# A change to a kernel

A Trainium2 kernel in raw Bass. Each change is traced through the code before it is run; then its result is given, and at the end why.

## The inputs

From the reference program:

~~~python
kernel_name = 'mk_gnn_resnorm_d4_gnn_r8_b8c20f'
~~~

The reference program's inputs, by name, type and shape:

~~~text
x: float32 [6250, 128]
src: int32 [206250]
dst: int32 [206250]
edge_attr_64: float32 [206250, 64]
L0_gnn_W_gat: float32 [128, 128]
L0_gnn_att_src: float32 [4, 32]
L0_gnn_att_dst: float32 [4, 32]
L0_gnn_bias: float32 [128]
L0_gnn_W_skip: float32 [128, 128]
L1_gnn_W_l: float32 [128, 128]
L1_gnn_b_l: float32 [128]
L1_gnn_W_r: float32 [128, 128]
L2_gnn_W1: float32 [128, 32]
L2_gnn_b1: float32 [32]
L2_gnn_W2: float32 [32, 128]
L2_gnn_b2: float32 [128]
L3_gnn_W1: float32 [320, 128]
L3_gnn_b1: float32 [128]
L3_gnn_W2: float32 [128, 128]
L3_gnn_b2: float32 [128]
L3_gnn_Wg: float32 [256, 128]
L3_gnn_bg: float32 [128]
L3_gnn_Wt: float32 [256, 128]
L3_gnn_bt: float32 [128]
L3_gnn_gamma: float32 [128]
L3_gnn_beta: float32 [128]
~~~

## The kernel

This version passes the check below. Parts that the changes do not touch are left out, as marked.

~~~python
from contextlib import ExitStack
import concourse.bass as bass
from concourse import mybir
ALU = mybir.AluOpType
ACT = mybir.ActivationFunctionType
AX = mybir.AxisListType
F32 = mybir.dt.float32
BF16 = mybir.dt.bfloat16
I32 = mybir.dt.int32
P = 128
EPS = 1e-5
BIG = float(2.0 ** 100)
SLOPE = 0.2
NO_NODE = 20000
UNROLL = 32
# ... lines 16 to 21 stand in the diff
FINE = 256
LIN = 7
XW = 132
AW = 133
def gnn(nc, A, out):
    N, DF = A["x"].shape
    E = A["src"].shape[0]
    DE = A["edge_attr_64"].shape[1]
    H, C = A["att_src"].shape
    HID = A["L2_W1"].shape[1]
    G = -(-N // P)
    T = -(-E // P)
    FULL = N // P
    TAIL = N - FULL * P
    STEPS = -(-(T + G - 1) // UNROLL) * UNROLL
    BODIES = STEPS // UNROLL
    CH = STEPS // P
    HI = G
    AC = SUB * HI
# ... lines 41 to 45 left out
    LAST = E - P
# ... lines 47 to 49 left out
    assert AC <= 512 and ASTEPS >= T + SG + 1 and (G - 1) % 3 == 0 and T <= 2048
    def dram(name, shape, dt):
        return nc.dram_tensor(name, shape, dt).ap()
    dst_pad = dram("dst_pad", [TP, P], I32)
    src_pad = dram("src_pad", [TP, P], I32)
    src_steps = dram("src_steps", [P, STEPS], I32)
# ... lines 56 to 61 stand in the diff
    tab_y1 = dram("tab_y1", [G * P, HID], F32)
    tab_y2 = dram("tab_y2", [G * P, HID], F32)
    tab_ps = dram("tab_ps", [G * P, P], F32)
    with ExitStack() as ctx:
        def sb(name, shape, dt=F32):
            return ctx.enter_context(nc.sbuf_tensor(name, shape, dt))
        def sem(name):
            return ctx.enter_context(nc.semaphore(name))
        X = sb("X", [P, G, P])
        ACC = sb("ACC", [P, G, AW])
        region = sb("region", [P, G * (XW + 2 * P)])
        TA = region[:, 0:G * XW].rearrange("p (g c) -> p g c", g=G)
        TB = region[:, G * XW:G * (XW + P)].rearrange("p (g c) -> p g c", g=G)
        TC = region[:, G * (XW + P):].rearrange("p (g c) -> p g c", g=G)
        region16 = region[:].bitcast(BF16)
        parts = region16[:, 0:G * 3 * P]
        acols = region16[:, G * 3 * P:G * 3 * P + 3 * P // SUB * AC].rearrange("p (b c) -> p b c", b=3)
        node_ad = sb("node_ad", [P, G, 2 * H])
        node_as = sb("node_as", [P, G, H])
        node_max = sb("node_max", [P, G, H])
        stat = sb("stat", [P, 4, G])
        count = sb("count", [P, G])
# ... lines 84 to 103 stand in the diff
        cmp = setup[:, 2 * VCH * P:3 * VCH * P]
        dg = setup[:, 3 * VCH * P:4 * VCH * P].rearrange("p (c v) -> p c v", c=VCH)
        first_i = setup[0:1, 4 * VCH * P:4 * VCH * P + T].bitcast(I32)
        first = setup[0:1, 0:T]
        vcol = sb("vcol", [P, 2, VCH])
        sidx = sb("sidx", [P, 5, CH])
# ... lines 110 to 117 stand in the diff
        for room in (ACC[:].rearrange("p g a -> p (g a)").bitcast(BF16), region16):
            LO.append(room[:, 0:4 * P].rearrange("p (k c) -> p k c", k=4))
# ... lines 120 to 138 stand in the diff
        p_self = tc[:, 2 * ACH * P + G * H:2 * ACH * P + 2 * G * H].rearrange("p (g h) -> p g h", g=G)
        flat = got[:].rearrange("p r w -> p (r w)")
        stage = flat[:, 0:LIN * P].rearrange("p (j c) -> p j c", j=LIN)
        xT = flat[:, LIN * P:2 * LIN * P].rearrange("p (j c) -> p j c", j=LIN)
        PS = ctx.enter_context(nc.psum_tensor("PS", [P, 8, 512], F32))
        ps_flat = PS[:].rearrange("p b c -> p (b c)")
        lin_in = ps_flat[:, 0:LIN * P].rearrange("p (j c) -> p j c", j=LIN)
        lin_o = ps_flat[:, 1024:1024 + LIN * 2 * P].rearrange("p (j c) -> p j c", j=LIN)
        s_in = sem("inputs_landed")
# ... lines 148 to 160 left out
        s_steps = sem("step_tables_written")
# ... lines 162 to 164 left out
        s_slot = sem("gather_slot_free")
# ... lines 166 to 174 left out
        s_tabw = sem("table_written")
# ... lines 176 to 189 left out
        class Pass:
            def __init__(self, name):
                self.idx = [sem(f"{name}_indices_landed{i}") for i in range(UNROLL // QUARTER)]
                self.got = [sem(f"{name}_gathered{i}") for i in range(RING)]
                self.d = sem(f"{name}_onehot_ready")
                self.seg = sem(f"{name}_segment_sums_ready")
                self.done = sem(f"{name}_step_done")
        main, fall = Pass("edge"), Pass("fallback")
        s_d, s_seg, s_done = main.d, main.seg, main.done
# ... lines 199 to 202 left out
        s_dT = sem("onehot_transposed")
        s_dTc = sem("onehotT_stored")
        s_ex = sem("expanded")
# ... lines 206 to 219 stand in the diff
        ag16 = sb("ag16", [P, ACH], mybir.dt.int16)
        BATCHES = STEPS // BATCH
        IN_BODY = UNROLL // BATCH
        def free(ap, w):
            return ap.unsqueeze(2).to_broadcast([P, ap.shape[1], w])
        def across(ap, n):
            return ap.unsqueeze(1).to_broadcast([P, n, ap.shape[1]])
        def part_table(w):
            return parts[:, 0:G * 3 * w].rearrange("p (g k c) -> p g k c", g=G, k=3)
        def at_start(i, k, n):
# ... lines 230 to 235 stand in the diff
            for j in range(3):
                group(0, j)
            with eng.Fori(1, (G - 1) // 3) as i:
                for j in range(3):
                    group(i, j)
            group((G - 1) // 3, 0)
        def choose(eng, d, dense, general):
            reg = eng.alloc_register(f"most_edges{d}")
            eng.load([reg], flag_i[0:1, 0:1])
            most = eng.snap(reg, min_val=0, max_val=1 << 24)
# ... lines 246 to 251 left out
        def _(sp):
# ... lines 253 to 257 left out
            for pad, lst, f in ((dst_pad, A["dst"], 0), (src_pad, A["src"], 1)):
                pf = pad.rearrange("t p -> (t p)")
                body = (T - 1) * P
                sp.dma_start(pf[0:body].rearrange("(a b) -> a b", b=P), lst[0:body].rearrange("(a b) -> a b", b=P)).then_inc(s_pad, 16)
                sp.dma_start(pad[T - 1:TP, :], fill[0:TP - T + 1, f, :]).then_inc(s_pad1, 16)
# ... lines 263 to 267 left out
            for n, w in enumerate(("gatT", "skipT", "WlT", "WrT")):
                sp.dma_start(wts[:, n, :], A[w]).then_inc(s_in, 16)
            sp.dma_start(wts[:, 4, 0:HID], A["L2_W1"]).then_inc(s_in, 16)
            sp.dma_start(wts[0:HID, 5, :], A["L2_W2"]).then_inc(s_in, 16)
            sp.dma_start(wts[:, 6, :], A["L3_W1"][0:P]).then_inc(s_in, 16)
            sp.dma_start(wts[:, 7, :], A["L3_W1"][P:2 * P]).then_inc(s_in, 16)
            sp.dma_start(wts[:, 8, :], A["L3_W2"]).then_inc(s_in, 16)
            sp.dma_start(wts[:, 9, :], A["L3_Wg"][0:P]).then_inc(s_in, 16)
# ... lines 276 to 282 stand in the diff
                sp.dma_start(rows[:, n, 0:row.shape[0]], row.partition_broadcast(P)).then_inc(s_in, 16)
            sp.wait_ge(s_tix, 3)
            with nc.allow_non_contiguous_dma(reason="small tables"):
                sp.dma_start(group_steps.rearrange("a (c p) -> p (a c)", p=P), tile_i[:, 0, :]).then_inc(s_steps, 16)
                sp.dma_start(base_steps.rearrange("a (c p) -> p (a c)", p=P), tile_i[:, 2, :]).then_inc(s_steps, 16)
                sp.wait_ge(s_atix, 2)
                sp.dma_start(asteps.rearrange("a (c p) -> p (a c)", p=P), ag16[:, :]).then_inc(s_steps, 16)
# ... lines 290 to 297 stand in the diff
                sp.wait_ge(s_tabr, n)
                sp.dma_start(tab.rearrange("(g p) f -> p g f", p=P), view).then_inc(s_tabw, 16)
            def first_indices(S, p):
                if p:
                    sp.wait_ge(S.done, p * STEPS)
                for r in range(UNROLL // QUARTER):
                    sp.dma_start(idx[:, r * QUARTER:(r + 1) * QUARTER], src_steps[:, r * QUARTER:(r + 1) * QUARTER]).then_inc(S.idx[r], 16)
            def refresh(S, p, i, r):
                sp.wait_ge(S.done, i * UNROLL + (r + 1) * QUARTER)
                at = (i - p * BODIES + 1) * UNROLL + r * QUARTER
                sp.dma_start(idx[:, r * QUARTER:(r + 1) * QUARTER], src_steps[:, bass.ds(at, QUARTER)]).then_inc(S.idx[r], 16)
# ... lines 309 to 326 left out
            def column_body(p, i, peeled, last):
                part = ABODY[p] // (UNROLL // QUARTER)
                at, behind = (part - 1, 1) if p == 0 else (part // 2, 2)
# ... lines 330 to 349 left out
            def dense(d):
                def load(i, j):
                    n = d * G + 3 * i + j
                    if not (isinstance(i, int) and i == 0):
                        sp.wait_ge(s_dmm, n - 2)
                    at = (3 * i + j) * (P // SUB) + 1
                    sp.dma_start(acols[:, j, :].rearrange("p (g c) -> p g c", g=P // SUB), adj[:, bass.ds(at, P // SUB), :]).then_inc(s_aload[j], 16)
                sp.wait_ge(s_parts, d + 1)
                dense_groups(sp, load)
            for d, (tab, view) in enumerate(((tab_x, X[:, :, :]), (tab_y1, Y), (tab_y2, Y))):
                write_table(2 + d, tab, view)
                sp.wait_ge(s_tabw, 16 * (2 + d))
                if d == 0:
# ... lines 363 to 390 stand in the diff
            sp.wait_ge(s_out, 32)
        @block.gpsimd
        def _(pool):
            nc.gpsimd.memset(fill[:, 0, :], NO_NODE).then_inc(s_fill, 1)
            nc.gpsimd.memset(fill[:, 1, :], 0).then_inc(s_fill, 1)
            nc.gpsimd.memset(ident[:], 0.0).then_inc(s_pool, 1)
            exact = dict(allow_small_or_imprecise_dtypes=True)
            nc.gpsimd.iota(iota[:], [[1, P]], base=0, channel_multiplier=0, **exact).then_inc(s_iota, 1)
            nc.gpsimd.iota(iota16[:], [[1, AC]], base=0, channel_multiplier=0, **exact).then_inc(s_iota, 1)
            nc.gpsimd.iota(sidx[:, 0, 0:CH], [[P, CH]], base=0, channel_multiplier=1, **exact).then_inc(s_iota, 1)
            nc.gpsimd.iota(atile[:, 0, :], [[P, ACH]], base=0, channel_multiplier=1, **exact).then_inc(s_iota, 1)
            nc.gpsimd.iota(vcol[:, 0, :], [[SUB * P, VCH]], base=SUB, channel_multiplier=SUB, **exact).then_inc(s_iota, 1)
            nc.gpsimd.iota(srow, [[1, VCH * P]], base=1, channel_multiplier=0, **exact).then_inc(s_iota, 1)
# ... lines 404 to 408 left out
            def tile_gather(cc, index):
                for f, pad in enumerate((dst_pad, src_pad)):
                    if cc >= 2:
                        pool.wait_ge(s_tf, 2 * (cc - 2) + f + 1)
                    nc.gpsimd.indirect_dma_start(
                        out=tile_rows[:, cc % 2, f, :], out_offset=None, in_=pad,
                        in_offset=bass.IndirectOffsetOnAxis(ap=index, axis=0)).then_inc(s_trow[2 * (cc % 2) + f], 16)
# ... lines 416 to 420 left out
            def gathers(S, p, tab, w, written):
                pool.wait_ge(s_tabw, 16 * written)
                def body(i, first):
                    for k in range(UNROLL):
                        r = k // QUARTER
                        if k % QUARTER == 0:
                            pool.wait_ge(S.idx[r], i * 16 + 16)
                        if not (first and p == 0 and k < RING):
                            pool.wait_ge(S.done, i * UNROLL + k - RING + 1)
                        pool.sem_inc(s_slot, 1)
                        nc.gpsimd.indirect_dma_start(
                            out=got[:, k % RING, 0:w], out_offset=None, in_=tab,
                            in_offset=bass.IndirectOffsetOnAxis(ap=idx[:, k:k + 1], axis=0)).then_inc(S.got[k % RING], 16)
                body(p * BODIES, True)
                with pool.Fori(p * BODIES + 1, (p + 1) * BODIES) as i:
                    body(i, False)
            gathers(main, 0, tab_proj, XW, 1)
            gathers(main, 1, tab_proj, XW, 1)
            pool.wait_ge(s_flag, 1)
# ... lines 440 to 446 stand in the diff
            first = p * BODIES
            beside = ABODY[p] if sub else 0
            behind = eng is nc.scalar or (eng is nc.tensor and p == 1)
# ... lines 450 to 455 left out
            def body(i, peeled):
                for k in range(UNROLL):
                    if k % 16 == 0 and loads:
                        loads(i, k // 16)
                    if not behind:
                        adjacency(i, k)
                    for lag, fn in stages:
                        if k >= lag:
                            fn(i, k - lag)
                        elif not peeled:
                            fn(i - 1, k - lag + UNROLL)
                    if behind:
                        adjacency(i, k)
# ... lines 469 to 472 left out
            most = max(lag for lag, _ in stages)
# ... lines 474 to 479 left out
        def group_loader(eng, p, lag, name):
            regs = [eng.alloc_register(f"{name}{k}") for k in range(16)]
            def loads(i, n):
                eng.load(regs, gtab[0:1, bass.ds((i - p * BODIES) * UNROLL + 16 * n + 16 - lag, 16)])
            def group(k):
                return eng.snap(regs[(k + lag) % 16], min_val=0, max_val=G - 1)
            return loads, group, regs
        def small_loader(eng, p, name):
            regs = [eng.alloc_register(f"{name}{k}") for k in range(16)]
            def loads(i, n):
                eng.load(regs, atab[0:1, bass.ds(adjacency_step(p, i, 16 * n) + 16, 16)])
            def group(k):
                return eng.snap(regs[k % 16], min_val=0, max_val=SG)
# ... lines 493 to 498 left out
        LINEARS = (
# ... lines 500 to 511 left out
        def _(pe):
# ... lines 513 to 545 left out
            def segment_sum(S, w, rhs, ready, paired=False):
                base = BODIES if S is main else 0
                def fn(i, k):
                    ready(i, k)
                    if paired:
                        if k % 2 == 0 and not opens(1, i, k, 4):
                            pe.wait_ge(S.done, i * UNROLL + k - 2)
                    elif not opens(base // BODIES, i, k, 2):
                        pe.wait_ge(S.done, i * UNROLL + k - 1)
                    nc.tensor.matmul(sums_bank(k, w, paired), D[:, k % DRING, :], rhs(k), start=True, stop=True).then_inc(S.seg, 1)
                return fn
# ... lines 557 to 583 left out
                def fn(i, kb):
                    b = adjacency_step(p, i, kb)
                    g = small(kb)
                    pe.wait_ge(s_ahot, 2 * b + 2)
                    if not at_start(i, kb, 2):
                        pe.wait_ge(s_acp, b - 1)
                    nc.tensor.matmul(PS[:, bass.ds(((g + 1) & 3) + 2, 1), 0:AC].rearrange("p a c -> p (a c)"), zero16[:], KEY[p][:, kb % 4, :],
                                     start=True, stop=False, skip_group_check=True)
                    nc.tensor.matmul(PS[:, bass.ds((g & 3) + 2, 1), 0:AC].rearrange("p a c -> p (a c)"), LO[p][:, kb % 4, :], KEY[p][:, kb % 4, :],
                                     start=False, stop=False, skip_group_check=True).then_inc(s_amm, 1)
# ... lines 594 to 597 left out
            loads, group, regs = group_loader(pe, 1, 4, "peg")
            def expand_scores(i, k):
                if k % BATCH == 0:
# ... lines 601 to 604 left out
                    for j in range(BATCH):
                        mm = nc.tensor.matmul(PS[:, 1, j * 2 * H:(j + 1) * 2 * H], DT[:, j, :],
# ... lines 607 to 617 left out
            def dense(d, w):
                table = part_table(w)
                pe.wait_ge(s_parts, d + 1)
                def multiply(i, j):
# ... lines 622 to 625 left out
                    for h in range(HI):
                        mm = nc.tensor.matmul(PS[:, j, 0:3 * w], cols[:, :, h], table[:, h, :, :].rearrange("p k c -> p (k c)"),
                                              start=(h == 0), stop=(h == HI - 1))
                    mm.then_inc(s_dmm, 1)
# ... lines 630 to 634 left out
            nc.tensor.transpose(PS[0:1, 0, 0:P], flag[:, 0:1], ident[:]).then_inc(s_flagf, 1)
            pe.wait_ge(s_flag, 1)
            linear_after = {0: (1, 2, 3), 1: (), 2: (4, 5)}
            for d, w in enumerate((P, HID, HID)):
                choose(pe, d, lambda: dense(d, w),
# ... lines 640 to 668 stand in the diff
        def _(act):
            act.sem_inc(s_linX, 1)
            requests = [0]
            def serve(out_, in_, func, scale=1.0):
# ... lines 673 to 675 left out
            def linear(L):
                tab = LINEARS[L][0]
                act.wait_ge(s_linr, L + 1)
                with act.Fori(L * NL, (L + 1) * NL) as i:
                    act.wait_ge(s_linT, i + 1)
                    nc.scalar.copy(stage, tab[:, bass.ds((i - L * NL) * LIN, LIN), 0:P]).then_inc(s_linw, 1)
                    act.wait_ge(s_linT, i + 2)
                    act.wait_ge(s_linY, i + 1)
                    nc.scalar.copy(xT, lin_in).then_inc(s_linX, 1)
# ... lines 685 to 693 left out
            def store_onehotT(i, k):
# ... lines 695 to 707 left out
            def column_copier(p):
                loads, small, regs = small_loader(act, p, f"aca{p}_")
                def fn(i, kb):
                    b = adjacency_step(p, i, kb)
                    g = small(kb)
                    if not at_start(i, kb, 1):
                        act.wait_ge(s_acp, b)
                    act.wait_ge(s_amm, b + 1)
                    if not at_start(i, kb, 6):
                        act.wait_ge(s_adma[(kb - 6) % 8], adjacency_step(p, i, 0) * 2 + 16 * ((kb - 6) // 8 + 1))
                    nc.scalar.copy(astage[:, bass.ds((g + 7) & 7, 1), :].rearrange("p a c -> p (a c)"),
                                   PS[:, bass.ds(((g + 3) & 3) + 2, 1), 0:AC].rearrange("p a c -> p (a c)")).then_inc(s_acp, 1)
# ... lines 720 to 727 left out
            def weights(i, k):
                if k % BATCH == 0:
# ... lines 730 to 734 left out
                    nc.scalar.activation(p4[:, slot], z4[:, slot, 2], ACT.Exp).then_inc(s_p, 1)
# ... lines 736 to 743 left out
            serve(TA[:, :, 0:P], TA[:, :, 0:P], ACT.Tanh)
            norm()
            linear(3)
# ... lines 747 to 763 stand in the diff
            serve(TC, TC, ACT.Tanh)
            norm()
            norm()
        @block.vector
        def _(dve):
            v = nc.vector
            dve.sem_inc(s_linO, 2)
# ... lines 771 to 773 left out
            def link(ins):
                chain[0] += 1
                ins.then_inc(s_chain, 1)
                dve.wait_ge(s_chain, chain[0])
# ... lines 778 to 781 left out
            def linear():
                L = linears[0]
# ... lines 784 to 792 left out
                        ins = v.tensor_tensor(o, o, y, ALU.add) if mode == "add" else v.tensor_copy(o, y)
                        ins.then_inc(s_linO, 2 // len(outs))
                dve.wait_ge(s_linO, 2 * (L + 1) * NL + 2)
            def layernorm(Z, scratch):
# ... lines 797 to 804 left out
                link(v.tensor_tensor(Z, Z, free(stat[:, 3, :], P), ALU.mult))
            def row(n, w=P):
                return across(rows[:, n, 0:w], G)
# ... lines 808 to 813 stand in the diff
                link(v.tensor_scalar(nident[:, h, :], ident[:], -BIG, None, ALU.mult))
            dve.wait_ge(s_dst, 32)
            link(v.tensor_copy(first, first_i))
            dve.sem_inc(s_vrow, 1)
# ... lines 818 to 822 left out
            dve.sem_inc(s_vrow, 1)
# ... lines 824 to 845 left out
            def tile_columns(first_c, chunks, convert, outs):
                lo, hi = 2 * first_c, 2 * (first_c + chunks)
                for n in range(lo, hi + 2):
# ... lines 849 to 854 left out
                    if n >= lo + 2:
                        m = n - 2
                        dve.wait_ge(s_tt, m + 1)
                        at = (m - lo) // 2 * P
                        v.tensor_copy(outs[m % 2][:, at:at + P], PS[:, 2 + m % 2, 0:P]).then_inc(s_tc, 1)
# ... lines 860 to 865 stand in the diff
            def column_or_place(c, b, f):
                if f == 0:
                    return v.tensor_scalar(tile_f[:, b, 0, :], tile_rows[:, b, 0, :], atile[:, 3, c:c + 1], None, ALU.subtract)
                return v.tensor_copy(tile_f[:, b, 1, :], tile_rows[:, b, 1, :])
            tile_columns(CH, ACH, column_or_place, (akey, alo))
# ... lines 871 to 877 left out
            def onehot(S, p):
                def fn(i, k):
                    if k % BATCH == 0:
                        g = i * UNROLL + k
                        if S is main and p == 0:
                            if not at_start(i, k, DRING):
                                dve.wait_ge(s_max, g + BATCH - DRING)
                        elif S is main:
                            if not opens(1, i, k, DRING):
                                dve.wait_ge(S.seg, g - STEPS + BATCH - DRING)
                        elif not at_start(i, k, DRING):
                            dve.wait_ge(S.seg, g + BATCH - DRING)
                        at, slot = (i - p * BODIES) * UNROLL + k, k % DRING
                        v.tensor_tensor(D[:, slot:slot + BATCH, :], across(iota[:], BATCH), free(dloc[:, bass.ds(at, BATCH)], P),
                                        ALU.is_equal).then_inc(S.d, BATCH)
# ... lines 893 to 907 left out
            loads, group, regs = group_loader(dve, 0, 6, "dvg")
# ... lines 909 to 930 left out
                def fn(i, kb):
                    b = adjacency_step(p, i, kb)
                    if kb % 2 == 0 and not at_start(i, kb, 4):
                        dve.wait_ge(s_amm, b - 2)
                    v.tensor_scalar(LO[p][:, kb % 4, :], iota16[:, 0:P], alo[:, bass.ds(b, 1)], None, ALU.is_equal).then_inc(s_ahot, 1)
                    v.tensor_scalar(KEY[p][:, kb % 4, :], iota16[:], akey[:, bass.ds(b, 1)], None, ALU.is_equal).then_inc(s_ahot, 1)
# ... lines 937 to 952 left out
            def add_sums(S, w, group, paired=False):
                def fn(i, k):
                    g = i * UNROLL + k
                    if not paired:
                        dve.wait_ge(S.seg, g + 1 - (STEPS if S is main else 0))
                    elif k % 2 == 0:
                        dve.wait_ge(S.seg, g + 2 - STEPS)
                    if not at_start(i, k, 1):
                        dve.wait_ge(S.done, g)
                    a = ACC[:, bass.ds(group(k), 1), 0:w].rearrange("p a c -> p (a c)")
                    v.tensor_tensor(a, a, sums_bank(k, w, paired), ALU.add).then_inc(S.done, 1)
                return fn
# ... lines 965 to 1023 left out
            def neighbour_sums(d, V, w):
# ... lines 1025 to 1045 left out
                most = dve.alloc_register(f"most_edges{d}")
# ... lines 1047 to 1073 left out
            dve.sem_inc(s_tabr, 1)
            neighbour_sums(2, Y, HID)
            dve.wait_ge(s_tabw, 16 * 4)
# ... lines 1077 to 1080 left out
            link(v.tensor_tensor(TC[:, :, 0:HID], hid, free(dinv[:], HID), ALU.mult))
            linear()
            link(v.tensor_tensor(ta, ta, row(5), ALU.add))
            link(v.scalar_tensor_tensor(out=X[:], in0=ta, scalar=0.0, in1=X[:], op0=ALU.max, op1=ALU.add))
            layernorm(X[:], TC)
# ... lines 1086 to 1102 stand in the diff
            link(v.tensor_tensor(TC, free(count[:], P), row(7), ALU.mult))
            link(v.tensor_tensor(ta, ta, TC, ALU.add))
            link(v.tensor_tensor(ta, ta, free(rcount[:], P), ALU.mult))
            linear()
# ... lines 1107 to 1127 left out
def kernel(**inputs):
# ... lines 1129 to 1132 left out
    arrays, A = {}, {}
# ... lines 1134 to 1137 left out
    for key, a in arrays.items():
        A[key[3:]] = nc.dram_tensor(key, a.shape, mybir.dt.from_np(a.dtype), kind="ExternalInput").ap()
# ... lines 1140 to 1143 left out
~~~

## The check

Each version is built for the chip and then run in the instruction-level simulator with its race detector on. The run must end, and the outputs must be finite and agree with the reference within bounds. A version can fail by a data race, a semaphore race, a deadlock, NaN or inf, wrong values, a read of memory that it has not written, or a refusal by the build. The simulator fills memory that was never written with NaN and refuses most reads of bytes that still belong to an earlier tile. The race detector takes semaphore waits and drains, with what follows from them, as order. Queue order serves between TensorE's matmuls and transposes, except in the row-tile case below; on another engine it does not order a compute instruction's write after an earlier compute instruction's read, whatever the distance. It also counts as data races, when nothing orders them, two engines on one PSUM bank and 32-partition quadrant, reads included; two matmuls from different row tiles of one tiling mode into one bank and quadrant; and two Pool instructions in which different Q7 cores both read or both write the same 16 partitions, the cores being counted from each operand's start partition. A wait on an engine's compute instruction covers its earlier compute instructions. Most reads of SBUF or PSUM bytes last written under another tensor's name are refused, padding included.

## Change 1, to the kernel above

~~~diff
--- before.py
+++ after.py
@@ -16,6 +16,9 @@
 RING = 16
 DRING = 16
 BATCH = 4
+SLOTS = 32
+ROWS = 8
+WORK = 9536
 QUARTER = 8
 SUB = 8
 ABODY = (16, 32)
@@ -56,6 +59,7 @@
     group_steps = dram("group_steps", [1, STEPS], I32)
     asteps = dram("asteps", [1, ACH * P], mybir.dt.int16)
     base_steps = dram("base_steps", [1, STEPS], I32)
+    place_rows = dram("place_rows", [STEPS, P], BF16)
     adj = dram("adj", [P, SG + 1, AC], BF16)
     tab_proj = dram("tab_proj", [G * P, XW], F32)
     tab_x = dram("tab_x", [G * P, P], F32)
@@ -84,20 +88,40 @@
         rcount = sb("rcount", [P, G])
         dinv = sb("dinv", [P, G])
         dloc = sb("dloc", [P, STEPS])
-        srcs = sb("srcs", [P, STEPS], I32)
+        srcs = sb("srcs", [P, STEPS + UNROLL], I32)
         gtab = sb("gtab", [1, 16 + STEPS + UNROLL], I32)
         atab = sb("atab", [1, 16 + ACH * P + 32], mybir.dt.int16)
         iota = sb("iota", [P, P])
         ident = sb("ident", [P, P])
-        nident = sb("nident", [P, H, P], BF16)
         iota16 = sb("iota16", [P, AC], mybir.dt.float16)
         flag = sb("flag", [P, 2])
         flag_i = sb("flag_i", [1, 1], I32)
         ones = sb("ones", [P, P])
         wts = sb("wts", [P, 14, P])
         rows = sb("rows", [P, 12, P])
-        fill = sb("fill", [8, 2, P], I32)
-        astage = sb("astage", [P, 8, AC], BF16)
+        work = sb("work", [P, WORK])
+        class Room:
+            def __init__(self, space):
+                self.space, self.at = space, 0
+            def take(self, n, dt=F32):
+                words = n if dt in (F32, I32) else n // 2
+                a = self.space[:, self.at:self.at + words]
+                self.at += words
+                assert self.at <= self.space.shape[1], (self.at, self.space.shape)
+                return a if dt == F32 else a.bitcast(dt)
+        early = Room(work[:])
+        got = early.take(RING * XW).rearrange("p (r w) -> p r w", r=RING)
+        D = early.take(DRING * P).rearrange("p (r c) -> p r c", r=DRING)
+        astage = early.take(8 * AC, BF16).rearrange("p (k c) -> p k c", k=8)
+        nident = early.take(H * P, BF16).rearrange("p (h c) -> p h c", h=H)
+        tile_rows = early.take(4 * P, I32).rearrange("p (a b c) -> p a b c", a=2, b=2)
+        tile_f = early.take(4 * P).rearrange("p (a b c) -> p a b c", a=2, b=2)
+        place16 = early.take(2 * P, BF16).rearrange("p (a c) -> p a c", a=2)
+        fill = early.take(2 * P, I32)[0:8].rearrange("p (a c) -> p a c", a=2)
+        m4 = early.take(4 * H).rearrange("p (k h) -> p k h", k=4)
+        z4 = early.take(6 * BATCH * H).rearrange("p (a b j h) -> p a b j h", a=2, b=3, j=BATCH)
+        p4 = early.take(2 * BATCH * H).rearrange("p (a j h) -> p a j h", a=2, j=BATCH)
+        msg = early.take(4 * AW).rearrange("p (k w) -> p k w", k=4)
         setup = ACC[:].rearrange("p g a -> p (g a)")
         trow = setup[:, 0:VCH * P]
         pos = setup[:, VCH * P:2 * VCH * P]
@@ -110,8 +134,6 @@
         tile_i = sb("tile_i", [P, 3, CH], I32)
         atile = sb("atile", [P, 4, ACH])
         atile_i = sb("atile_i", [P, ACH], I32)
-        tile_rows = sb("tile_rows", [P, 2, 2, P], I32)
-        tile_f = sb("tile_f", [P, 2, 2, P])
         alo = TC.rearrange("p g c -> p (g c)")[:, 0:ACH * P]
         akey = TC.rearrange("p g c -> p (g c)")[:, ACH * P:2 * ACH * P]
         LO, KEY = [], []
@@ -120,19 +142,29 @@
             KEY.append(room[:, 4 * P:4 * P + 4 * AC].rearrange("p (k c) -> p k c", k=4))
         zero16 = sb("zero16", [P, P], BF16)
         idx = sb("idx", [P, UNROLL], I32)
-        got = sb("got", [P, RING, XW])
-        D = sb("D", [P, DRING, P])
-        DT = tile_f[:].rearrange("p a b c -> p (a b) c")
+        DT = tile_f.rearrange("p a b c -> p (a b) c")
         diag = setup[:, 2048:2048 + 4 * H * P].rearrange("p (k h e) -> p k h e", k=4, h=H)
         ND = setup[:, 4096:4096 + 8 * P // 2].bitcast(BF16).rearrange("p (k c) -> p k c", k=8)
-        m4 = sb("m4", [P, 4, H])
-        z4 = sb("z4", [P, 2, 3, BATCH, H])
-        p4 = sb("p4", [P, 2, BATCH, H])
-        msg = sb("msg", [P, 4, AW])
-        ef = sb("ef", [P, 8, DE])
-        efT = sb("efT", [DE, 2, P])
-        pre = sb("pre", [P, 2, P])
-        silu_out = sb("silu_out", [P, 2, P])
+        late = Room(work[:])
+        edge_got = late.take(SLOTS * P).rearrange("p (q j c) -> p q j c", j=BATCH, c=P)
+        ef = late.take(16 * DE).rearrange("p (q j f) -> p q j f", q=4, j=BATCH)
+        silu_out = late.take(4 * BATCH * P)
+        silu_low = late.take(2 * BATCH * P)
+        places = late.take(2 * ROWS * P, BF16).rearrange("p (b j e) -> p b j e", b=2, j=ROWS)
+        spare = Room(region[:, G * P // 2:G * XW])
+        silu_end = spare.take(2 * BATCH * P, BF16).rearrange("p (q j c) -> p q j c", q=2, j=BATCH)
+        efT = spare.take(2 * 2 * P).rearrange("p (q k e) -> p q k e", q=2, k=2)
+        hot = spare.take(16 * P, BF16).rearrange("p (q j c) -> p q j c", q=4, j=BATCH)
+        hotT = spare.take(2 * BATCH * P, BF16).rearrange("p (q j e) -> p q j e", q=2, j=BATCH)
+        def batches(flat_ap, n):
+            return flat_ap.rearrange("p (q j c) -> p q j c", q=n, j=BATCH)
+        def top_half(flat_ap):
+            return flat_ap.bitcast(BF16).rearrange("p (n two) -> p n two", two=2)[:, :, 1]
+        silu_top, low_top = batches(top_half(silu_out), 4), batches(top_half(silu_low), 2)
+        silu_out, silu_low = batches(silu_out, 4), batches(silu_low, 2)
+        dst_top = top_half(region[:, G * XW:G * (XW + P)]).rearrange("p (g c) -> p g c", g=G)
+        dst_mid = top_half(region[:, G * (XW + P):]).rearrange("p (g c) -> p g c", g=G)
+        dst_end = region[:, 0:G * P // 2].bitcast(BF16).rearrange("p (g c) -> p g c", g=G)
         tc = TC.rearrange("p g c -> p (g c)")
         Y = TB.rearrange("p g c -> p (g c)")[:, 0:G * HID].rearrange("p (g c) -> p g c", g=G)
         s0 = tc[:, 2 * ACH * P:2 * ACH * P + G * H].rearrange("p (g h) -> p g h", g=G)
@@ -206,14 +238,26 @@
         s_z = sem("logit_step")
         s_p = sem("weights_ready")
         s_msg = sem("messages_ready")
-        s_ef = [sem(f"edge_features_landed{i}") for i in range(8)]
+        s_ef = [sem(f"edge_features_landed{i}") for i in range(4)]
+        s_egot = [sem(f"edge_rows_gathered{i}") for i in range(SLOTS // BATCH)]
+        s_eidx = sem("edge_indices_ready")
         s_fT = sem("edge_features_transposed")
         s_fTc = sem("edge_featuresT_stored")
+        s_hotT = sem("edge_onehotT_ready")
+        s_sum = sem("edge_linear_ready")
         s_pre = sem("preactivation_ready")
         s_silu = sem("silu_ready")
+        s_low = sem("silu_remainder_ready")
+        s_end = sem("silu_end_ready")
+        s_hot = sem("edge_onehot_ready2")
+        s_eseg = sem("edge_sums_ready")
+        s_add = sem("edge_sums_added")
+        s_places = [sem(f"place_rows_landed{i}") for i in range(2)]
+        s_p16 = sem("place_rows_converted")
+        s_pw = sem("place_rows_written")
         s_out = sem("output_written")
         block = ctx.enter_context(nc.Block())
-        NW = 14 + 12
+        NW = 15 + 12
         x_in = A["x"]
         srow = setup[:, 4 * VCH * P + T:5 * VCH * P + T]
         junk = region16[:, 0:2048]
@@ -230,6 +274,29 @@
             return isinstance(i, int) and i == 0 and k < n
         def opens(p, i, k, n):
             return isinstance(i, int) and i == p * BODIES and k < n
+        def early_batch(i, q, n):
+            return isinstance(i, int) and i == 0 and q < n
+        def run_batches(eng, stages, loads=None):
+            most = max(lag for lag, _ in stages)
+            def body(i, peeled):
+                for q in range(IN_BODY):
+                    if loads and q % 4 == 0:
+                        loads(i, q // 4)
+                    for lag, fn in stages:
+                        if q >= lag:
+                            fn(i, q - lag)
+                        elif not peeled:
+                            fn(i - 1, q - lag + IN_BODY)
+            body(0, True)
+            with eng.Fori(1, BODIES) as i:
+                body(i, False)
+            if most and loads:
+                loads(BODIES, 0)
+            for q in range(most):
+                for lag, fn in stages:
+                    if q < lag:
+                        fn(BODIES - 1, q - lag + IN_BODY)
+        EDGE_BANKS = (0, 1, 6, 7)
         def adjacency_step(p, i, kb):
             return p * BODIES * ABODY[0] + (i - p * BODIES) * ABODY[p] + kb
         def dense_groups(eng, group):
@@ -276,7 +343,8 @@
             sp.dma_start(wts[:, 10, :], A["L3_Wt"][0:P]).then_inc(s_in, 16)
             sp.dma_start(wts[:, 11, :], A["L3_Wg"][P:2 * P]).then_inc(s_in, 16)
             sp.dma_start(wts[:, 12, :], A["L3_Wt"][P:2 * P]).then_inc(s_in, 16)
-            sp.dma_start(wts[0:DE, 13, :], A["L3_W1"][2 * P:2 * P + DE]).then_inc(s_in, 16)
+            for h in range(2):
+                sp.dma_start(wts[h * DE:(h + 1) * DE, 13, :], A["L3_W1"][2 * P:2 * P + DE]).then_inc(s_in, 16)
             for n, b in enumerate(("L0_bias", "att_src", "att_dst", "L1_b", "L2_b1", "L2_b2", "L3_b1", "L3_b2",
                                    "L3_bg", "L3_bt", "gamma", "beta")):
                 row = A[b].rearrange("h c -> (h c)") if len(A[b].shape) == 2 else A[b]
@@ -290,8 +358,11 @@
             sp.wait_ge(s_steps, 48)
             sp.dma_start(gtab[:, 16:16 + STEPS], group_steps).then_inc(s_gtab, 16)
             sp.dma_start(atab[:, 16:16 + ACH * P], asteps).then_inc(s_gtab, 16)
+            for c in range(CH):
+                sp.wait_ge(s_p16, c + 1)
+                sp.dma_start(place_rows[c * P:(c + 1) * P, :], place16[:, c % 2, :]).then_inc(s_pw, 16)
             sp.wait_ge(s_tc, 2 * CH)
-            sp.dma_start(src_steps, srcs[:, :]).then_inc(s_steps, 16)
+            sp.dma_start(src_steps, srcs[:, 0:STEPS]).then_inc(s_steps, 16)
             sp.wait_ge(s_steps, 64)
             sp.wait_ge(s_gtab, 32)
             def write_table(n, tab, view):
@@ -363,28 +434,32 @@
                     sp.wait_ge(s_flag, 1)
                 choose(sp, d, lambda: dense(d), lambda: refresh_all(fall, d))
             write_table(5, tab_ps, TA[:, :, 0:P])
-            first_indices(main, 2)
+            sp.wait_ge(s_pw, 16 * CH)
             base_regs = [sp.alloc_register(f"base{k}") for k in range(16)]
-            def features(i, half, first):
-                sp.load(base_regs, base_steps[0:1, bass.ds((i - 2 * BODIES) * UNROLL + 16 * half, 16)])
-                for k in range(16 * half, 16 * half + 16):
-                    base = sp.snap(base_regs[k % 16], min_val=0, max_val=LAST)
-                    if not (first and k < 8):
-                        sp.wait_ge(s_done, i * UNROLL + k - 7)
-                    sp.dma_start(ef[:, k % 8, :], A["edge_attr_64"][bass.ds(base, P), :]).then_inc(s_ef[k % 8], 16)
-                    if k % 8 == 7 and not (first and k == 7):
-                        r = k // 8 - 1
-                        if r < 0:
-                            refresh(main, 2, i - 1, UNROLL // QUARTER - 1)
-                        elif not (isinstance(i, int) and i == 3 * BODIES - 1):
-                            refresh(main, 2, i, r)
-            for half in range(2):
-                features(2 * BODIES, half, True)
-            with sp.Fori(2 * BODIES + 1, 3 * BODIES - 1) as i:
-                for half in range(2):
-                    features(i, half, False)
-            for half in range(2):
-                features(3 * BODIES - 1, half, False)
+            place_list = place_rows.rearrange("s e -> (s e)")
+            def features(i, q):
+                n = i * IN_BODY + q
+                if not early_batch(i, q, 4):
+                    sp.wait_ge(s_fT, n - 3)
+                for j in range(BATCH):
+                    base = sp.snap(base_regs[(q % 4) * BATCH + j], min_val=0, max_val=LAST)
+                    sp.dma_start(ef[:, q % 4, j, :], A["edge_attr_64"][bass.ds(base, P), :]).then_inc(s_ef[q % 4], 16)
+            def place_load(i, q):
+                b = q // 2 % 2
+                if not early_batch(i, q, 4):
+                    sp.wait_ge(s_hotT, i * IN_BODY + q - 2)
+                sp.dma_start(places[:, b].rearrange("p j e -> p (j e)"),
+                             place_list[bass.ds((i * UNROLL + q * BATCH) * P, ROWS * P)].partition_broadcast(P)).then_inc(s_places[b], 16)
+            def edge_inputs(i):
+                for q in range(IN_BODY):
+                    if q % 4 == 0:
+                        sp.load(base_regs, base_steps[0:1, bass.ds(i * UNROLL + q * BATCH, 16)])
+                    if q % 2 == 0:
+                        place_load(i, q)
+                    features(i, q)
+            edge_inputs(0)
+            with sp.Fori(1, BODIES) as i:
+                edge_inputs(i)
             sp.wait_ge(s_tabr, 6)
             sp.dma_start(out[0:FULL * P].rearrange("(g p) f -> p g f", p=P), X[:, 0:FULL, :]).then_inc(s_out, 16)
             sp.dma_start(out[FULL * P:N].unsqueeze(1), X[0:TAIL, FULL:G, :]).then_inc(s_out, 16)
@@ -440,7 +515,21 @@
             for d, (tab, w) in enumerate(((tab_x, P), (tab_y1, HID), (tab_y2, HID))):
                 pool.wait_ge(s_tabw, 16 * (2 + d))
                 choose(pool, d, lambda: pool.sem_inc(s_slot, 1), lambda: gathers(fall, d, tab, w, 2 + d))
-            gathers(main, 2, tab_ps, P, 5)
+            pool.wait_ge(s_tabw, 16 * 5)
+            pool.wait_ge(s_eidx, IN_BODY)
+            def edge_rows(i, first):
+                for q in range(IN_BODY):
+                    if not first:
+                        pool.wait_ge(s_pre, (i - 1) * IN_BODY + q + 1)
+                        pool.wait_ge(s_eidx, i * IN_BODY + q + 1)
+                    pool.sem_inc(s_slot, 1)
+                    for j in range(BATCH):
+                        nc.gpsimd.indirect_dma_start(
+                            out=edge_got[:, q, j, :], out_offset=None, in_=tab_ps,
+                            in_offset=bass.IndirectOffsetOnAxis(ap=idx[:, q * BATCH + j:q * BATCH + j + 1], axis=0)).then_inc(s_egot[q], 16)
+            edge_rows(0, True)
+            with pool.Fori(1, BODIES) as i:
+                edge_rows(i, False)
         def landed(eng, S, i, k):
             eng.wait_ge(S.got[k % RING], i * (16 * UNROLL // RING) + 16 * (k // RING + 1))
         def run_pass(eng, p, stages, loads=None, sub=(), subloads=None):
@@ -640,29 +729,42 @@
                        lambda: run_pass(pe, d, ((0, segment_sum(fall, w, lambda k: got[:, k % RING, 0:w], gathered_ready)),)))
                 for L in linear_after[d]:
                     linear(L)
-            loads, group, regs = group_loader(pe, 2, 1, "pem")
-            def transpose_both(i, k):
-                g = (i - 2 * BODIES) * UNROLL + k
-                pe.wait_ge(s_ef[k % 8], (i - 2 * BODIES) * (16 * UNROLL // 8) + 16 * (k // 8 + 1))
-                if not (isinstance(i, int) and i == 2 * BODIES and k < 2):
-                    pe.wait_ge(s_fTc, g - 1)
-                pe.wait_ge(s_d, i * UNROLL + k + 1)
-                pe.wait_ge(s_dTc, BATCHES + g - 1)
-                nc.tensor.transpose(PS[:, k % 2, 0:P], D[:, k % DRING, :], ident[:]).then_inc(s_dT, 1)
-                nc.tensor.transpose(PS[0:DE, 2 + k % 2, 0:P], ef[:, k % 8, :], ident[:]).then_inc(s_fT, 1)
-            def edge_linear(i, k):
-                g = (i - 2 * BODIES) * UNROLL + k
-                pe.wait_ge(s_dTc, BATCHES + g + 1)
-                pe.wait_ge(s_fTc, g + 1)
-                if not (isinstance(i, int) and i == 2 * BODIES and k < 2):
-                    pe.wait_ge(s_pre, g - 1)
-                o = PS[:, 4 + k % 2, 0:P]
-                nc.tensor.matmul(o, DT[:, k % 2, :], TB[:, bass.ds(group(k), 1), :].rearrange("p a c -> p (a c)"), start=True, stop=False)
-                nc.tensor.matmul(o, efT[:, k % 2, :], wts[0:DE, 13, :], start=False, stop=True).then_inc(s_ex, 1)
-            def silu_ready(i, k):
-                pe.wait_ge(s_silu, (i - 2 * BODIES) * UNROLL + k + 1)
-            run_pass(pe, 2, ((0, transpose_both), (1, edge_linear),
-                             (3, segment_sum(main, P, lambda k: silu_out[:, k % 2, :], silu_ready))), loads)
+            loads, group, regs = group_loader(pe, 0, BATCH, "pem")
+            def transpose_features(i, q):
+                n = i * IN_BODY + q
+                pe.wait_ge(s_ef[q % 4], i * 128 + 64 * (q // 4 + 1))
+                if not early_batch(i, q, 2):
+                    pe.wait_ge(s_fTc, n - 1)
+                for k in range(2):
+                    mm = nc.tensor.transpose(PS[:, 2 + q % 2, k * P:(k + 1) * P], ef[:, q % 4, 2 * k:2 * k + 2, :].rearrange("p j f -> p (j f)"), ident[:])
+                mm.then_inc(s_fT, 1)
+            def edge_linear(i, q):
+                n = i * IN_BODY + q
+                pe.wait_ge(s_fTc, n + 1)
+                pe.wait_ge(s_hotT, n + 1)
+                if not early_batch(i, q, 4):
+                    pe.wait_ge(s_silu, n - 3)
+                for j in range(BATCH):
+                    o, h = PS[:, EDGE_BANKS[q % 4], j * P:(j + 1) * P], j % 2
+                    nc.tensor.matmul(o, efT[h * DE:(h + 1) * DE, q % 2, j // 2, :], wts[h * DE:(h + 1) * DE, 13, :], start=True, stop=False)
+                    g = group(q * BATCH + j)
+                    for part in (dst_top, dst_mid, dst_end):
+                        mm = nc.tensor.matmul(o, hotT[:, q % 2, j, :], part[:, bass.ds(g, 1), :].rearrange("p a c -> p (a c)"),
+                                              start=False, stop=part is dst_end)
+                mm.then_inc(s_sum, 1)
+            def edge_segments(i, q):
+                n = i * IN_BODY + q
+                pe.wait_ge(s_end, n + 1)
+                pe.wait_ge(s_hot, n + 1)
+                if not early_batch(i, q, 2):
+                    pe.wait_ge(s_add, BATCH * (n - 1))
+                for j in range(BATCH):
+                    o = PS[:, 4 + q % 2, j * P:(j + 1) * P]
+                    nc.tensor.matmul(o, hot[:, q % 4, j, :], silu_top[:, q % 4, j, :], start=True, stop=False)
+                    nc.tensor.matmul(o, hot[:, q % 4, j, :], low_top[:, q % 2, j, :], start=False, stop=False)
+                    mm = nc.tensor.matmul(o, hot[:, q % 4, j, :], silu_end[:, q % 2, j, :], start=False, stop=True)
+                mm.then_inc(s_eseg, 1)
+            run_batches(pe, ((0, transpose_features), (1, edge_linear), (3, edge_segments)), loads)
             for L in (6, 7, 8):
                 linear(L)
         @block.scalar
@@ -747,17 +849,19 @@
             linear(4)
             norm()
             linear(5)
-            def store_featuresT(i, k):
-                g = (i - 2 * BODIES) * UNROLL + k
-                act.wait_ge(s_fT, g + 1)
-                act.wait_ge(s_ex, BATCHES + g - 1)
-                nc.scalar.copy(efT[:, k % 2, :], PS[0:DE, 2 + k % 2, 0:P]).then_inc(s_fTc, 1)
-            def silu(i, k):
-                g = (i - 2 * BODIES) * UNROLL + k
-                act.wait_ge(s_pre, g + 1)
-                act.wait_ge(s_seg, STEPS + g - 1)
-                nc.scalar.activation(silu_out[:, k % 2, :], pre[:, k % 2, :], ACT.Silu).then_inc(s_silu, 1)
-            run_pass(act, 2, ((0, store_onehotT), (0, store_featuresT), (2, silu)))
+            def store_features(i, q):
+                n = i * IN_BODY + q
+                act.wait_ge(s_fT, n + 1)
+                if not early_batch(i, q, 2):
+                    act.wait_ge(s_sum, n - 1)
+                nc.scalar.copy(efT[:, q % 2].rearrange("p k e -> p (k e)"), PS[:, 2 + q % 2, 0:2 * P]).then_inc(s_fTc, 1)
+            def silu(i, q):
+                n = i * IN_BODY + q
+                act.wait_ge(s_pre, n + 1)
+                if not early_batch(i, q, 4):
+                    act.wait_ge(s_eseg, n - 3)
+                nc.scalar.activation(silu_out[:, q % 4].rearrange("p j c -> p (j c)"), PS[:, EDGE_BANKS[q % 4], :], ACT.Silu).then_inc(s_silu, 1)
+            run_batches(act, ((0, store_features), (1, silu)))
             for L in (6, 7, 8):
                 linear(L)
             serve(TB, TB, ACT.Sigmoid)
@@ -808,6 +912,7 @@
             v.memset(X[96:P, FULL:G, :], 0.0).then_inc(s_xpad, 1)
             link(v.memset(ones[:], 1.0))
             link(v.memset(gtab[:], 0))
+            link(v.memset(srcs[:, STEPS:STEPS + UNROLL], 0))
             link(v.memset(atab[:], 0))
             dve.wait_ge(s_iota, 7)
             for h in range(H):
@@ -860,6 +965,9 @@
                 dve.wait_ge(s_tc, hi)
             def local_or_source(c, b, f):
                 if f == 0:
+                    if c >= 2:
+                        dve.wait_ge(s_pw, 16 * (c - 1))
+                    v.tensor_scalar(place16[:, b, :], tile_rows[:, b, 0, :], sidx[:, 4, c:c + 1], None, ALU.subtract).then_inc(s_p16, 1)
                     return v.tensor_scalar(tile_f[:, b, 0, :], tile_rows[:, b, 0, :], sidx[:, 4, c:c + 1], None, ALU.subtract)
                 return v.tensor_copy(tile_f[:, b, 1, :], tile_rows[:, b, 1, :])
             tile_columns(0, CH, local_or_source, (dloc, srcs))
@@ -1086,17 +1194,54 @@
             linear()
             dve.sem_inc(s_tabr, 1)
             link(v.tensor_tensor(TB, TB, row(6), ALU.add))
+            v.tensor_copy(idx[:], srcs[:, 0:UNROLL]).then_inc(s_eidx, IN_BODY)
             link(v.memset(ACC[:], 0.0))
-            loads, group, regs = group_loader(dve, 2, 4, "dvm")
-            def preactivation(i, k):
-                g = (i - 2 * BODIES) * UNROLL + k
-                dve.wait_ge(s_ex, BATCHES + g + 1)
-                landed(dve, main, i, k)
-                if not (isinstance(i, int) and i == 2 * BODIES and k < 2):
-                    dve.wait_ge(s_silu, g - 1)
-                v.tensor_tensor(pre[:, k % 2, :], got[:, k % RING, 0:P], PS[:, 4 + k % 2, 0:P], ALU.add).then_inc(s_pre, 1)
-            run_pass(dve, 2, ((0, onehot(main, 2)), (2, preactivation), (4, add_sums(main, P, group))), loads)
-            dve.wait_ge(s_done, 3 * STEPS)
+            link(v.tensor_tensor(TC, TB, dst_top, ALU.subtract))
+            dve.wait_ge(s_tabw, 16 * 5)
+            link(v.tensor_tensor(dst_end, TC, dst_mid, ALU.subtract))
+            loads, group, regs = group_loader(dve, 0, 4 * BATCH, "dvm")
+            def onehot_rows(i, q):
+                n, b = i * IN_BODY + q, q // 2 % 2
+                dve.wait_ge(s_places[b], i * 32 + 16 * (q // 4 + 1))
+                if not early_batch(i, q, 2):
+                    dve.wait_ge(s_sum, n - 1)
+                v.tensor_scalar(hotT[:, q % 2].rearrange("p j e -> p (j e)"),
+                                places[:, b, (q % 2) * BATCH:(q % 2 + 1) * BATCH, :].rearrange("p j e -> p (j e)"),
+                                sidx[:, 0, 0:1], None, ALU.is_equal).then_inc(s_hotT, 1)
+            def preactivation(i, q):
+                n = i * IN_BODY + q
+                dve.wait_ge(s_sum, n + 1)
+                dve.wait_ge(s_egot[q], 64 * i + 64)
+                o = PS[:, EDGE_BANKS[q % 4], :]
+                v.tensor_tensor(o, edge_got[:, q].rearrange("p j c -> p (j c)"), o, ALU.add).then_inc(s_pre, 1)
+                v.tensor_copy(idx[:, q * BATCH:(q + 1) * BATCH], srcs[:, bass.ds((i + 1) * UNROLL + q * BATCH, BATCH)]).then_inc(s_eidx, 1)
+            def remainder(i, q):
+                n = i * IN_BODY + q
+                dve.wait_ge(s_silu, n + 1)
+                if not early_batch(i, q, 2):
+                    dve.wait_ge(s_eseg, n - 1)
+                v.tensor_tensor(silu_low[:, q % 2], silu_out[:, q % 4], silu_top[:, q % 4], ALU.subtract).then_inc(s_low, 1)
+            def remainder_end(i, q):
+                dve.wait_ge(s_low, i * IN_BODY + q + 1)
+                v.tensor_tensor(silu_end[:, q % 2], silu_low[:, q % 2], low_top[:, q % 2], ALU.subtract).then_inc(s_end, 1)
+            def edge_onehot(i, q):
+                if not early_batch(i, q, 4):
+                    dve.wait_ge(s_eseg, i * IN_BODY + q - 3)
+                v.tensor_tensor(hot[:, q % 4], across(iota[:], BATCH), free(dloc[:, bass.ds(i * UNROLL + q * BATCH, BATCH)], P),
+                                ALU.is_equal).then_inc(s_hot, 1)
+            def add_step(j):
+                def fn(i, q):
+                    n = i * IN_BODY + q
+                    if j == 0:
+                        dve.wait_ge(s_eseg, n + 1)
+                    if not (j == 0 and early_batch(i, q, 1)):
+                        dve.wait_ge(s_add, BATCH * n + j)
+                    a = ACC[:, bass.ds(group(q * BATCH + j), 1), 0:P].rearrange("p a c -> p (a c)")
+                    v.tensor_tensor(a, a, PS[:, 4 + q % 2, j * P:(j + 1) * P], ALU.add).then_inc(s_add, 1)
+                return fn
+            run_batches(dve, ((4, add_step(0)), (0, onehot_rows), (4, add_step(1)), (1, preactivation), (4, add_step(2)),
+                              (2, remainder), (4, add_step(3)), (2, edge_onehot), (2, remainder_end)), loads)
+            dve.wait_ge(s_add, STEPS)
             link(v.tensor_copy(TC, sums))
             dve.wait_ge(s_tabw, 16 * 5)
             linear()
~~~

### Trace

1. Hunks in order.
 - Constants SLOTS, ROWS and WORK; a new DRAM table `place_rows`.
 - `got`, `D`, `astage`, `nident`, `tile_rows`, `tile_f`, `fill`, `m4`, `z4`, `p4` and `msg` move into `work` (early). `edge_got`, `ef`, `silu_out`, `silu_low` and `places` alias it (late).
 - `spare` is cut from `region[:, G*P//2:G*XW]` for `silu_end`, `efT`, `hot` and `hotT`. `dst_top`, `dst_mid` and `dst_end` are bf16 views of TB, TC and TA bytes.
 - New semaphores; NW goes from 26 to 27; helper `run_batches`.
 - SP: `wts` slot 13 loaded twice, `place_rows` stores, a new feature and place loader.
 - Pool: `edge_rows`.
 - PE: `transpose_features` (banks 2, 3), `edge_linear` (banks 0, 1, 6, 7), `edge_segments` (banks 4, 5).
 - ACT: `store_features`, `silu`.
 - DVE: the `srcs` tail, `place16`, the bf16 splits and the new stages.

2. Late room size. `edge_got` takes 32*128 = 4096 words. With DE = 64, needed for two features to fill 128 transposed partitions, `ef` takes 1024 (to 5120). `silu_out` takes 2048 (7168), `silu_low` 1024 (8192) and `places` 2*8*128/2 = 1024 (9216). 9216 is below 9536. All share the name `work`, so no cross-name read arises. The early room depends on G and H and is guarded by an assertion.

3. `NW = 15 + 12`. The weight loads now number 13 in slots 0 to 12 plus two in slot 13, which gives 15. The count agrees.

4. `place_rows` handshake. DVE writes `place16[:, b, :]` for c = 0 and 1 freely. At c = 2 it waits `s_pw >= 16`, the store of c = 0, and at c = 3 it waits 32. SP waits `s_p16 >= c + 1` and stores. Could two stores in flight let the count pass early? At c = 2, store 1 cannot be issued before `s_p16 >= 2`, yet it may be in flight beside store 0. Increments from both can then sum to 16 before store 0 has fully landed. The Trainium skill's DMA page warns of exactly this for a shared semaphore. SP has no wait on store 0 before issuing store 1, so this is a possible weak wait on `place16`. It is kept as a secondary suspicion.

5. Index hand-over. DVE copies `srcs[:, 0:UNROLL]` into `idx` and increments `s_eidx` by 8. Pool waits 8, then in body 1 at q = 0 waits `s_pre >= 1` and `s_eidx >= 9`. `preactivation(0, 0)` waits `s_egot[0] >= 64`, adds, increments `s_pre` to 1, copies the next four columns and increments `s_eidx` to 9. In the last body the copy reads columns STEPS to STEPS+31, which the new memset fills. No cycle, and the gathers have read `idx` before it is rewritten.

6. Banks 2 and 3 in `transpose_features`. Could DVE still be reading `lin_o` (banks 2 to 5) of linear 5? `ef` is loaded only after `sp.wait_ge(s_tabr, 5)`, and DVE raises that after its `linear()` has waited for all output copies. PE waits `s_ef[0] >= 64`. Closed by that chain.

7. `edge_got` covers words 0 to 4095, where `stage` and `xT` of linear 5 lay. Pool waits `s_tabw >= 80`, which follows `s_tabr`, so those reads are over.

8. `spare` lies inside TA, and TA is the source of `write_table(5, tab_ps, TA[:, :, 0:P])`. Who may write spare bytes while that DMA still reads them? `s_tabw >= 80` says that the DMA has ended.
 - DVE: `dve.wait_ge(s_tabw, 16 * 5)` stands before `dst_end`, and `hotT`, `hot` and `silu_end` come later in its program. Covered.
 - ACT: `efT` is written by `store_features`. At (0, 0) it does `act.wait_ge(s_fT, 1)`; the `s_sum` wait is skipped by `early_batch(i, q, 2)`. Then comes the copy.
 - `s_fT` comes from PE, where `transpose_features(0, 0)` waits only for `s_ef[0] >= 64`; the `s_fTc` wait is skipped.
 - `s_ef` comes from the SP loads, which are issued after the table DMA with `sp.wait_ge(s_pw, 16 * CH)` between, a semaphore of much earlier stores.
 - No link of the chain waits on `s_tabw`. In `write_table` SP waits on `s_tabr` before the DMA, never after it.

9. Does the address really overlap? `silu_end` takes 2*4*128/2 = 512 words, so `efT` covers region words 64G+512 to 64G+1023. The spare total is 512+512+1024+512 = 2560, so G must be at least 38. At G = 40 `efT` is words 3072 to 4095, and TA runs to 5279 with rows of 132, of which the DMA reads 128. Nearly all of `efT` lies in rows being read. The DMA page states that completion is not FIFO per issuing engine, so issue order on SP may not help. No wait on `s_tabw` stands between the DMA read of TA and the ACT write of `efT[0]`. The second batch, (0, 1), has no such wait either.

10. `edge_linear` row tiles. For j = 0 the feature matmul uses partitions 0 to 63, for j = 1 partitions 64 to 127, both into bank 0 over the same quadrants (bank index `EDGE_BANKS[q % 4]`). These are two row tiles of one mode, and there is no semaphore between them, only three full-array matmuls. The check does not accept queue order across row tiles, and the PSUM page leaves this to software. Whether the full-array matmuls between count as order is not stated. This is a second possible conflict of the same class.

11. Remaining places. PSUM writes by DVE and ACT stay fp32. `silu` reads a bank after `s_pre`, and its reuse waits `s_silu >= n - 3`. `edge_segments` frees banks 4 and 5 by `s_add >= 4(n-1)`. `dst_end` is written before `s_hotT` can rise, so `edge_linear` reads it ordered. On values, non-local destinations rounded to bf16 stay outside 0 to 127, since integers of that range are exact. The three-part splits keep near-fp32 accuracy.

12. Weighing. No deadlock, unwritten read or wrong sum emerged. No wait on `s_tabw` covers the TA read for `tab_ps` before ACT's `efT` write, on any schedule, so a race there is suspected. The row-tile pair and the `s_pw` count come second. The forecast is a data race, met at the first edge batch.

Verdict before the run: it fails with a data race (chance of passing: 6 in 100).

### Result

The version failed with a semaphore race.

~~~text
SemaphoreRace: DVE (I-21851) waits for semaphore $238 place_rows_written >= 16, which can be met by SP (I-101) (incremented it to 16) and also by SP (I-103) (incremented it to 32): on hardware the wait may pass after either.
~~~

## Trying a fix

Step 4: `$238` is `s_pw`; DVE's wait for 16 is its `c == 2` wait, and I-101 and I-103 are likely stores 0 and 1. SP must order each store behind its predecessor. Step 8's `efT` write also gets an SP wait on `s_tabw`, before the feature loads.

~~~diff
--- before.py
+++ after.py
@@ -360,4 +360,6 @@
             sp.dma_start(atab[:, 16:16 + ACH * P], asteps).then_inc(s_gtab, 16)
             for c in range(CH):
+                if c:
+                    sp.wait_ge(s_pw, 16 * c)
                 sp.wait_ge(s_p16, c + 1)
                 sp.dma_start(place_rows[c * P:(c + 1) * P, :], place16[:, c % 2, :]).then_inc(s_pw, 16)
@@ -436,4 +438,5 @@
             write_table(5, tab_ps, TA[:, :, 0:P])
             sp.wait_ge(s_pw, 16 * CH)
+            sp.wait_ge(s_tabw, 16 * 5)
             base_regs = [sp.alloc_register(f"base{k}") for k in range(16)]
             place_list = place_rows.rearrange("s e -> (s e)")
~~~

Store c now starts only after all earlier increments of `s_pw`, so every value DVE waits for has one meaning. SP waits on its own issued stores, which adds no cycle. The `s_tabw` wait reaches ACT through `s_ef` and `s_fT` before `efT` is written. The half-height matmuls of `edge_linear` in one bank remain the main risk, though full-height matmuls stand between them; other hidden races are possible. Chance of passing: 72 in 100.

The patched version failed with a data race.

~~~text
PsumBankConflict: PSUM bank conflict (core 0): PE WRITE(PS) and the earlier PE WRITE(PS) both use PSUM bank 0, partitions 0-31, and nothing orders them: the earlier instruction is PE instruction #21185 and engine PE is only synchronized with PE instructions through #21182. PSUM collision: two Tensor Engine matmuls from different row tiles (stationary operands at SBUF partitions 0 and 64, tiling mode 64x128) write the same PSUM bank quadrant (partitions 0-127 and 0-127) without ordering. The PE array runs different row tiles of one tiling mode concurrently; on trn2 this is NRT error 1004 (PSUM_COLLISION) at 4 or more fp32 columns per matmul and silently wrong sums at 1-2 columns. Order the two with a semaphore wait, or put them on different banks. (neuron-cc's scheduler fences such pairs, in a pass concourse does not run; Tile serializes the accesses to each PSUM bank.)
[cut]
~~~

### A second try, on top of the first

The first fault is gone; a fault of the change that it hid now shows, named second in step 10. In `edge_linear` the feature matmul of even `j` takes `efT` and `wts` from partitions 0 to 63, that of odd `j` from 64 to 127. All four write one bank of `EDGE_BANKS`, bank 0 first. The earlier write is PE #21185, likely `j == 0` of batch 0, while PE is synchronized only through #21182. The three full-height matmuls between do not count as order. A repair needs a PE wait on each feature matmul before the next, at `j` = 1, 2 and 3. `s_ex` stands at `BATCHES` here, as the replaced pass's waits show, and is otherwise unused in this one, so no semaphore is added. Bank reuse four batches later already follows `s_silu`.

~~~diff
--- before.py
+++ after.py
@@ -750,5 +750,9 @@
                 for j in range(BATCH):
                     o, h = PS[:, EDGE_BANKS[q % 4], j * P:(j + 1) * P], j % 2
-                    nc.tensor.matmul(o, efT[h * DE:(h + 1) * DE, q % 2, j // 2, :], wts[h * DE:(h + 1) * DE, 13, :], start=True, stop=False)
+                    if j:
+                        pe.wait_ge(s_ex, BATCHES + (BATCH - 1) * n + j)
+                    mm = nc.tensor.matmul(o, efT[h * DE:(h + 1) * DE, q % 2, j // 2, :], wts[h * DE:(h + 1) * DE, 13, :], start=True, stop=False)
+                    if j < BATCH - 1:
+                        mm.then_inc(s_ex, 1)
                     g = group(q * BATCH + j)
                     for part in (dst_top, dst_mid, dst_end):
~~~

Each batch adds three to `s_ex`, at `j` 0, 1 and 2; the waits at `j` 1 to 3 ask for `BATCHES + 3n + j`, exactly the increments issued so far. Each waits on an earlier PE matmul, so no cycle arises, and `s_sum` keeps its count. The neighbouring row tiles become ordered in all four banks. The risk is a wrong base of `s_ex` or a further fault in the later stages that this one hid. Chance of passing: 80 in 100.

The patched version passed the check.

The run confirms both reported orders; no chip ran the patched version. The patch cures both faults. It gives up the overlap of two `place_rows` stores: SP now waits for each before the next, although two slots exist. "SP must order each store behind its predecessor" is too strong, since one semaphore for each slot of `place16` would also keep the counts apart. "A repair needs a PE wait" is too strong as well, since the message also offers different banks. The `s_tabw` wait, which was added for step 8, was not tested alone.

## Why change 1 failed

The rule for `s_pw` comes from the check's message and from the Trainium skill's DMA page: the 16 engines of a DMA finish independently, so partial counts of two DMAs in flight can add up to 16. Before the change there was no `place16` and no such store.

The second rule is that matmuls from different row tiles of one tiling mode may run concurrently, so two of them that write one PSUM bank and quadrant need a wait or an explicit drain between them, or different banks. Before the change each feature matmul took `efT` and `wts` from partition 0 on, so there was one row tile. No run here shows whether a chip would overlap two of them past the three full-height matmuls between.

A chip is exposed to the first fault too: DVE could overwrite slot 0 while store 0 still reads it, leaving wrong place numbers in `place_rows`. No chip run shows this.

The trace in hindsight. Step 4 had the first cause, yet called it "a secondary suspicion", and step 12 ranked it below the suspected `efT` race. The forecast of a data race at the first edge batch was therefore wrong in kind and in place for the first run. A wait that different increments can meet is a failure of its own, and nothing between stores 0 and 1 orders them on any schedule. That code also stands in setup, before the edge batches.

Step 10 was right about the row tiles but left open whether the full-array matmuls between count as order. The run of the first try shows that the check does not count them, and step 12 ranked this fault too low as well.

Step 9 miscounts: at G = 40, `efT` is words 3072 to 3583, not 4095. The overlap with TA stands. The chain of step 8 has no wait on `s_tabw` in the printed code, though no run reported a race there. The first run stopped at the semaphore race, and from the first try on SP waits for `s_tabw` before the feature loads.

To carry over. When a change adds a double-buffered DMA store, check whether a second store can be issued both before the first one's wait has passed and before the first has landed. If so, a wait on a shared count below the total of the stores issued does not prove that the first has landed, and it should rank as a certain fault under a checker that rejects ambiguous waits. When matmuls begin to take operands from different row tiles of one tiling mode, such as two partition halves, check that no PSUM bank and quadrant is written from both without a wait or an explicit drain between.
